# A change to a kernel

A Trainium2 kernel in raw Bass. Each change is traced through the code before it is run; then its result is given, and at the end why.

## The inputs

From the reference program:

~~~python
kernel_name = 'mk_dlrm_tower_d1_rec_r8_e760a1'
~~~

The reference program's inputs, by name, type and shape:

~~~text
dense_ctx: float32 [1024, 16]
ids: int32 [1024, 32]
tbl_0: float32 [1000, 64]
tbl_1: float32 [1000, 64]
tbl_2: float32 [1000, 64]
tbl_3: float32 [12500, 64]
tbl_4: float32 [125000, 64]
tbl_5: float32 [1250, 64]
tbl_6: float32 [1250, 64]
tbl_7: float32 [1000, 64]
tbl_8: float32 [1250, 64]
tbl_9: float32 [1250, 64]
tbl_10: float32 [1250, 64]
tbl_11: float32 [12500, 64]
tbl_12: float32 [1250, 64]
tbl_13: float32 [125000, 64]
tbl_14: float32 [12500, 64]
tbl_15: float32 [12500, 64]
tbl_16: float32 [12500, 64]
tbl_17: float32 [1250, 64]
tbl_18: float32 [1250, 64]
tbl_19: float32 [1000, 64]
tbl_20: float32 [1250, 64]
tbl_21: float32 [12500, 64]
tbl_22: float32 [1000, 64]
tbl_23: float32 [1250, 64]
tbl_24: float32 [1000, 64]
tbl_25: float32 [1250, 64]
tbl_26: float32 [12500, 64]
tbl_27: float32 [125000, 64]
tbl_28: float32 [1000, 64]
tbl_29: float32 [1250, 64]
tbl_30: float32 [1250, 64]
tbl_31: float32 [1250, 64]
W_top1: float32 [512, 512]
b_top1: float32 [512]
W_top2: float32 [512, 256]
b_top2: float32 [256]
W_top3: float32 [256, 1]
L0_rec_w: float32 [496, 64, 64]
~~~

## The kernel

This version passes the check below. Lines that stand in the diff are not repeated here, as marked.

~~~python
from contextlib import ExitStack
import concourse.bass as bass
from concourse import mybir
FIELDS, EMBED, BATCH, DENSE = 32, 64, 1024, 16
PAIRS = FIELDS * (FIELDS - 1) // 2
P = 128
COLS = 512
# ... lines 8 to 80 stand in the diff
    u32 = mybir.dt.uint32
    ALU = mybir.AluOpType
    ACT = mybir.ActivationFunctionType
    ctx = ExitStack()
    with ctx:
        def sb(name, shape, dt=f32):
            return ctx.enter_context(nc.sbuf_tensor(name, shape, dt))
        def ps(name, shape):
            return ctx.enter_context(nc.psum_tensor(name, shape, f32))
        def sem(name):
            return ctx.enter_context(nc.semaphore(name))
# ... lines 92 to 101 stand in the diff
        ys = sb("ys", [1, BATCH])
        wt1 = sb("wt1", [P, BLOCKS, H1])
        wt2 = sb("wt2", [P, H1 // P, H2])
        wt3 = sb("wt3", [P, H2 // P])
        b1 = sb("b1", [P, H1 // P])
# ... lines 107 to 133 stand in the diff
        summed = sem("summed")
        z_ready = sem("z_ready")
# ... lines 136 to 169 stand in the diff
            sp.dma_start(out, ys[:]).then_inc(y_stored, 16)
            sp.wait_ge(y_stored, 16)
        @block.gpsimd
        def _(pool):
            pool.wait_ge(ids_loaded, 16)
            def gather(h, j, c, f):
                if not c and not f:
                    used = j + 1 - ROWS_RING
                    if h == 0 and table_slot <= j < ROWS_RING:
                        used = (j - table_slot) // 2 + 1
                    pool.wait_ge(transposed, nth(h, used, COUPLES))
                n = ((h * COUPLES + j) * CHUNKS + c) * 2 + f
                pool.indirect_dma_start(
                    rows[:, j % ROWS_RING, c, f * EMBED:(f + 1) * EMBED], None, tables[2 * j + f],
                    bass.IndirectOffsetOnAxis(ap=idx[:, n:n + 1].bitcast(u32), axis=0),
# ... lines 185 to 193 stand in the diff
                else:
                    gather(*step)
        @block.scalar
        def _(act):
# ... lines 198 to 330 stand in the diff
                    pe.wait_ge(gathered[j], (h + 1) * gathers)
                else:
                    assert PASSES == 2 and j % COUPLES < AHEAD
                    pe.wait_ge(gathered[j % COUPLES], gathers)
                pe.wait_ge(x_ready, nth(h, j, COUPLES))
                for c in range(CHUNKS):
# ... lines 337 to 372 stand in the diff
                pe.wait_ge(drained, nth(h, 2 * q + 2, DUOS))
                k = q % BLOCK
                if k == 0:
# ... lines 376 to 389 stand in the diff
            pe.wait_ge(consts_loaded, 2 * 16)
            with pe.Fori(0, PASSES) as h:
                for d in range(DUOS):
                    for j in couples_at(d):
                        transpose_couple(h, j)
                    products_of_duo(h, d)
                    q = d // 2
                    if d % 2 and q > SUM_QUADS and q % SUM_QUADS:
                        for n in range(q - SUM_QUADS - 1, q - 1):
                            sum_quad(h, n)
                last = BLOCKS - 1
                buffer_is_free(h, DUOS)
# ... lines 402 to 429 stand in the diff
    import numpy as np
    import concourse.bacc as bacc
    from concourse import mybir as mb
    from concourse.bass_utils import run_bass_kernel_spmd
    w = np.asarray(inputs["L0_rec_w"])
    ids = np.asarray(inputs["ids"])
    dense = np.asarray(inputs["dense_ctx"])
    wtop1 = np.asarray(inputs["W_top1"])
    number, n = {}, 0
    for i in range(FIELDS - 1):
        for j in range(i + 1, FIELDS):
            number[i, j] = n
            n += 1
    def pair(a, b):
        i, j = ORDER[a], ORDER[b]
        return (number[i, j], w[number[i, j]]) if i < j else (number[j, i], w[number[j, i]].T)
# ... lines 446 to 464 stand in the diff
    arrays = {
        "ids_d": ids[:, ORDER].reshape(PASSES, CHUNKS, P, COUPLES, 2).transpose(2, 0, 3, 1, 4).reshape(P, -1),
        "wtiles_d": wtiles.reshape(QUADS, EMBED, QUAD * P),
        "wtop1_d": wt1,
        "btop1_d": np.asarray(inputs["b_top1"]).reshape(H1 // P, P).T,
        "wtop2_d": np.asarray(inputs["W_top2"]).reshape(H1 // P, P, H2).transpose(1, 0, 2),
        "btop2_d": np.asarray(inputs["b_top2"]).reshape(H2 // P, P).T,
        "wtop3_d": np.asarray(inputs["W_top3"]).reshape(H2 // P, P).T,
        "dense_d": dense_rows,
        "eye_d": np.eye(P, dtype=np.float32),
        "window_d": window,
        "small_ids_d": ids[:COLS, SMALL].T,
        "numbers_d": np.arange(P * K_TILES, dtype=np.float32).reshape(P, K_TILES),
    }
    for f in range(FIELDS):
        arrays[f"tbl_{f}_d"] = np.asarray(inputs[f"tbl_{f}"])
    arrays = {k: np.ascontiguousarray(v) for k, v in arrays.items()}
    nc = bacc.Bacc("TRN2", target_bir_lowering=False, num_devices=1)
    ap = {k: nc.dram_tensor(k, v.shape, mb.dt.from_np(v.dtype), kind="ExternalInput").ap()
          for k, v in arrays.items()}
    out = nc.dram_tensor("y_d", (1, BATCH), mb.dt.float32, kind="ExternalOutput").ap()
    build(nc, out, ap["ids_d"], [ap[f"tbl_{f}_d"] for f in ORDER], ap["wtiles_d"], ap["wtop1_d"],
          ap["btop1_d"], ap["wtop2_d"], ap["btop2_d"], ap["wtop3_d"], ap["dense_d"], ap["eye_d"],
          ap["window_d"], ap["small_ids_d"], ap["numbers_d"])
    r = run_bass_kernel_spmd(nc, [arrays], core_ids=[0])
    return r.results[0]["y_d"].reshape(BATCH, 1)
~~~

## The check

Each version is built for the chip and then run in the instruction-level simulator with its race detector on. The run must end, and the outputs must be finite and agree with the reference within bounds. A version can fail by a data race, a semaphore race, a deadlock, NaN or inf, wrong values, a read of memory that it has not written, or a refusal by the build. The simulator fills memory that was never written with NaN and refuses most reads of bytes that still belong to an earlier tile. The race detector takes semaphore waits and drains, with what follows from them, as order. Queue order serves between TensorE's matmuls and transposes, except in the row-tile case below; on another engine it does not order a compute instruction's write after an earlier compute instruction's read, whatever the distance. It also counts as data races, when nothing orders them, two engines on one PSUM bank and 32-partition quadrant, reads included; two matmuls from different row tiles of one tiling mode into one bank and quadrant; and two Pool instructions in which different Q7 cores both read or both write the same 16 partitions, the cores being counted from each operand's start partition. A wait on an engine's compute instruction covers its earlier compute instructions. Most reads of SBUF or PSUM bytes last written under another tensor's name are refused, padding included.

## Change 1, to the kernel above

~~~diff
--- before.py
+++ after.py
@@ -8,73 +8,85 @@
 PASSES = BATCH // COLS
 CHUNKS = COLS // P
 COUPLES = FIELDS // 2
-TILES = COUPLES * COUPLES
 QUAD = 4
-QUADS = TILES // QUAD
-DUOS = TILES // 2
 BLOCK = 16
-BLOCKS = QUADS // BLOCK
 H1, H2 = 512, 256
 MLP_DUOS = 4
-SLOTS = DUOS + MLP_DUOS
 PS_BUFS = 3
-W_RING = 4
-S_RING = 4
+RING = 4
 Q_RING = 4
-POOL_SLACK = 2.0
-APART = 5
-SECOND_FIELD = 3
-GATHER_SLACK = 4.0
-PROD_RING = 4
+ROWS_RING = 8
 SUM_QUADS = 2
-ROWS_RING = 8
-K_ROWS = 125
-K_TILES = 8
 LOOKAHEAD = 2
 AHEAD = 2
+APART = 5
+K_ROWS, K_TILES = 125, 8
 SMALL = [0, 1, 2, 7]
 ORDER = SMALL + [f for f in range(FIELDS) if f not in SMALL]
-def tile_of(t):
-    j = int(t ** 0.5 + 1e-9)
-    return t - j * j, j
+def all_tiles():
+    tiles = []
+    for a in range(0, FIELDS, 4):
+        b, c, d, first, second = a + 1, a + 2, a + 3, a // 2, a // 2 + 1
+        tiles += [(first, i, a, b) for i in range(a)]
+        tiles += [(second, i, c, d) for i in range(a)]
+        plain, special = [(second, b, c, d)], [(second, d, a, c), (second, a, c, b)]
+        tiles += special + plain if len(tiles) % 2 == 0 else plain + special
+    return tiles
+TILES = all_tiles()
+DUOS = len(TILES) // 2
+QUADS = len(TILES) // QUAD
+BLOCKS = -(-QUADS // BLOCK)
+SLOTS = DUOS + MLP_DUOS
 def first_duo(j):
-    return j * j // 2
+    return min(t for t, tile in enumerate(TILES) if tile[0] >= j) // 2
+def last_q_duo(j):
+    return max(t for t, tile in enumerate(TILES) if j in (tile[2] // 2, tile[3] // 2)) // 2
+def last_x_duo(j):
+    return max(t for t, tile in enumerate(TILES) if tile[1] // 2 == j) // 2
 def couples_at(d):
     at = {j: max(0, first_duo(j) - LOOKAHEAD) for j in range(AHEAD, COUPLES)}
     for n in range(AHEAD):
         at[COUPLES + n] = DUOS - 4 * (AHEAD - n)
     return [j for j in at if at[j] == d]
+def slot_of(q):
+    return q % QUADS % RING
+def uses(slot):
+    return (QUADS - slot + RING - 1) // RING
+def quad_before(q):
+    return q - RING if q < QUADS else max(n for n in range(QUADS) if n % RING == slot_of(q))
+def buffer_of(slot):
+    return slot % PS_BUFS * 2
+def nth(h, n, per_pass):
+    return h * per_pass + (per_pass + n)
 def pool_order():
-    GATHER, LOW, QUAD_US, MLP_US, START, SLACK = 1.04, 1.25, 2.9, 22.0, 22.0, POOL_SLACK
+    gather_us, low_us, quad_us, mlp_us, start = 1.04, 1.25, 2.9, 22.0, 22.0
+    margin_low, margin_gather = 2.0, 4.0
     def at(h, q):
-        return START + QUAD_US * q + (QUADS * QUAD_US + MLP_US) * h
+        return start + quad_us * q + (QUADS * quad_us + mlp_us) * h
     gathers = [(h, j, c, f) for h in range(PASSES) for j in range(AHEAD * (h == 0), COUPLES)
                for c in range(CHUNKS) for f in range(2)]
     def spare(now):
-        least, n = 1e9, 0
-        for h, j, c, f in gathers:
-            n += 1
+        least = 1e9
+        for n, (h, j, c, f) in enumerate(gathers):
             if c == CHUNKS - 1 and f:
                 early = (first_duo(j) - LOOKAHEAD) / 2 if j >= AHEAD else -6
-                least = min(least, at(h, early) - GATHER_SLACK - now - n * GATHER)
+                least = min(least, at(h, early) - margin_gather - now - (n + 1) * gather_us)
         return least
-    order, now, next_quad = [], 0.0, (0, S_RING)
-    while gathers or next_quad[0] < PASSES:
-        h, q = next_quad
-        if h < PASSES and now + LOW > at(h, q) - SLACK:
-            next_quad = (h, q + 1) if q + 1 < QUADS else (h + 1, 0)
-        elif h < PASSES and now >= at(h, q - S_RING) + 2 and spare(now) > LOW:
+    order, now, quad = [], 0.0, RING
+    while gathers or quad < PASSES * QUADS:
+        h, q = divmod(quad, QUADS)
+        if h < PASSES and now + low_us > at(h, q) - margin_low:
+            quad += 1
+        elif h < PASSES and now >= at(h, q - RING) + 2 and spare(now) > low_us:
             order.append((h, q))
-            now += LOW
-            next_quad = (h, q + 1) if q + 1 < QUADS else (h + 1, 0)
+            now += low_us
+            quad += 1
         elif gathers:
             order.append(gathers.pop(0))
-            now += GATHER
+            now += gather_us
         else:
             now += 0.5
     return order
-def nth(h, n, per_pass):
-    return h * per_pass + (per_pass + n)
 def build(nc, out, ids, tables, wtiles, wtop1, btop1, wtop2, btop2, wtop3, dense_rows, eye, ones,
           small_ids, row_numbers):
     f32, f32r, i32 = mybir.dt.float32, mybir.dt.float32r, mybir.dt.int32
@@ -92,10 +104,10 @@
         rows = sb("rows", [P, ROWS_RING, CHUNKS, 2 * EMBED])
         xs = sb("xs", [P, FIELDS, COLS], f32r)
         qs = sb("qs", [P, Q_RING, COLS])
-        wraw = sb("wraw", [P, W_RING, QUAD * P])
-        whigh = sb("whigh", [P, S_RING, QUAD * P], f32r)
-        wlow = sb("wlow", [P, S_RING, QUAD * P], f32r)
-        prod = sb("prod", [P, PROD_RING * QUAD, COLS])
+        wraw = sb("wraw", [P, RING, QUAD * P])
+        whigh = sb("whigh", [P, RING, QUAD * P], f32r)
+        wlow = sb("wlow", [P, RING, QUAD * P], f32r)
+        prod = sb("prod", [P, RING * QUAD, COLS])
         zs = sb("zs", [P, BLOCKS, COLS])
         h1s = sb("h1s", [P, H1 // P, COLS])
         h2s = sb("h2s", [P, H2 // P, COLS])
@@ -107,27 +119,27 @@
         b2 = sb("b2", [P, H2 // P])
         idx = sb("idx", [P, PASSES * COUPLES * CHUNKS * 2], i32)
         ident = sb("ident", [P, P])
+        window = sb("window", [P, 62])
         first_ids = h1s[:, :, :].bitcast(i32)
         numbers = sb("numbers", [P, K_TILES])
         table_slot = ROWS_RING - 2 * AHEAD
-        window = sb("window", [P, 62])
         pbuf = ps("pbuf", [P, 2 * PS_BUFS, COLS])
         zacc = ps("zacc", [P, COLS])
         tps = ps("tps", [P, COLS])
         ids_loaded = sem("ids_loaded")
+        numbers_loaded = sem("numbers_loaded")
+        small_loaded = [sem(f"small_loaded{n}") for n in range(2 * AHEAD)]
         consts_loaded = sem("consts_loaded")
         mlp_loaded = sem("mlp_loaded")
-        numbers_loaded = sem("numbers_loaded")
-        small_loaded = [sem(f"small_loaded{n}") for n in range(2 * AHEAD)]
         one_hot = sem("one_hot")
         looked_up = sem("looked_up")
         gathered = [sem(f"gathered{j}") for j in range(COUPLES)]
-        raw_loaded = [sem(f"raw_loaded{s}") for s in range(W_RING)]
+        raw_loaded = [sem(f"raw_loaded{s}") for s in range(RING)]
         transposed = sem("transposed")
         x_high = sem("x_high")
         x_ready = sem("x_ready")
         w_high = sem("w_high")
-        w_ready = [sem(f"w_ready{s}") for s in range(S_RING)]
+        w_ready = [sem(f"w_ready{s}") for s in range(RING)]
         products = sem("products")
         drained = sem("drained")
         mlp_drained = sem("mlp_drained")
@@ -136,34 +148,39 @@
         dense_loaded = sem("dense_loaded")
         y_stored = sem("y_stored")
         def wait_low(eng, h, q):
-            eng.wait_ge(w_ready[q % S_RING], nth(h, q // S_RING + 1, QUADS // S_RING))
+            past, of = divmod(q, QUADS)
+            per_pass = uses(slot_of(q))
+            eng.wait_ge(w_ready[slot_of(q)], nth(h, past * per_pass + of // RING + 1, per_pass))
+        def table_of(n):
+            return rows[0:K_ROWS, table_slot + n, :, :].rearrange("p a b -> p (a b)")
+        def transposed_bank(prologue, j):
+            return zacc if prologue and j % 2 else tps
         block = ctx.enter_context(nc.Block())
         @block.sync
         def _(sp):
+            def load_quad(q):
+                for half in range(2):
+                    sp.dma_start(wraw[EMBED * half:EMBED * (half + 1), slot_of(q), :],
+                                 wtiles[q % QUADS]).then_inc(raw_loaded[slot_of(q)], 16)
             sp.dma_start(idx[:], ids).then_inc(ids_loaded, 16)
             sp.dma_start(numbers[:], row_numbers).then_inc(numbers_loaded, 16)
-            def load_quad(q):
-                for half in range(2):
-                    sp.dma_start(wraw[EMBED * half:EMBED * (half + 1), q % W_RING, :],
-                                 wtiles[q % QUADS]).then_inc(raw_loaded[q % W_RING], 16)
             for n in range(2 * AHEAD):
                 sp.dma_start(first_ids[:, n, :], small_ids[n:n + 1].to_broadcast([P, COLS])
                              ).then_inc(small_loaded[n], 16)
-                sp.dma_start(rows[0:K_ROWS, table_slot + n, :, :].rearrange("p a b -> p (a b)"),
-                             tables[n].rearrange("(p t) e -> p (t e)", t=K_TILES)
+                sp.dma_start(table_of(n), tables[n].rearrange("(p t) e -> p (t e)", t=K_TILES)
                              ).then_inc(small_loaded[n], 16)
-            for q in range(W_RING):
+            for q in range(RING):
                 load_quad(q)
             sp.dma_start(ident[:], eye).then_inc(consts_loaded, 16)
             sp.dma_start(window[:], ones).then_inc(consts_loaded, 16)
             for to, of in ((wt1, wtop1), (wt2, wtop2), (wt3, wtop3), (b1, btop1), (b2, btop2)):
                 sp.dma_start(to[:], of).then_inc(mlp_loaded, 16)
             with sp.Fori(0, PASSES) as h:
-                for q in range(W_RING, QUADS + W_RING):
-                    wait_low(sp, h, q - W_RING)
+                for q in range(RING, QUADS + RING):
+                    wait_low(sp, h, quad_before(q))
                     load_quad(q)
                     if q == 8:
-                        sp.wait_ge(products, nth(h, DUOS + 2 - SLOTS, SLOTS))
+                        sp.wait_ge(products, nth(h, 2 - MLP_DUOS, SLOTS))
                         sp.dma_start(zs[:], dense_rows[bass.ds(h, 1)].rearrange("o p b c -> (o p) b c")
                                      ).then_inc(dense_loaded, 16)
             sp.wait_ge(mlp_drained, MLP_DUOS * (PASSES + 1))
@@ -185,9 +202,9 @@
                 ).then_inc(gathered[j], 16)
             def low_halves_of_quad(h, q):
                 pool.wait_ge(w_high, nth(h, q + 1, QUADS))
-                nc.gpsimd.tensor_tensor(wlow[:, q % S_RING, :], wraw[:, q % W_RING, :],
-                                        whigh[:, q % S_RING, :].bitcast(f32), ALU.subtract
-                                        ).then_inc(w_ready[q % S_RING], 1)
+                nc.gpsimd.tensor_tensor(wlow[:, slot_of(q), :], wraw[:, slot_of(q), :],
+                                        whigh[:, slot_of(q), :].bitcast(f32), ALU.subtract
+                                        ).then_inc(w_ready[slot_of(q)], 1)
             for step in pool_order():
                 if len(step) == 2:
                     low_halves_of_quad(*step)
@@ -198,133 +215,153 @@
             act.sem_inc(w_high, QUADS)
             act.sem_inc(x_high, COUPLES)
             act.sem_inc(mlp_drained, MLP_DUOS)
-            def duos_before(n):
-                return n if n > 0 else n - MLP_DUOS
             def high_halves_of_quad(h, q):
-                slot = q % W_RING
-                act.wait_ge(raw_loaded[slot], h * (32 * QUADS // W_RING) + 32 * (q // W_RING + 1))
-                act.wait_ge(products, nth(h, duos_before(2 * (q - S_RING) + 2), SLOTS))
-                nc.scalar.activation(whigh[:, q % S_RING, :], wraw[:, slot, :], ACT.Copy).then_inc(w_high, 1)
-            def high_halves_of_couple(h, j):
+                past, of = divmod(q, QUADS)
+                n = past * uses(slot_of(q)) + of // RING + 1
+                act.wait_ge(raw_loaded[slot_of(q)], h * (32 * uses(slot_of(q))) + 32 * n)
+                if q >= RING:
+                    act.wait_ge(products, nth(h, 2 * quad_before(q) + 2, SLOTS))
+                nc.scalar.activation(whigh[:, slot_of(q), :], wraw[:, slot_of(q), :], ACT.Copy
+                                     ).then_inc(w_high, 1)
+            def high_halves_of_couple(h, j, prologue=False):
                 past, of = divmod(j, COUPLES)
                 act.wait_ge(transposed, nth(h, j + 1, COUPLES))
-                if j >= Q_RING:
-                    act.wait_ge(drained, nth(h, first_duo(j - Q_RING + 1) + 1, DUOS))
-                else:
-                    act.wait_ge(drained, nth(h, 0, DUOS))
-                nc.scalar.activation(qs[:, j % Q_RING, :], tps[:], ACT.Copy)
-                last = ((COUPLES - 1) ** 2 + min(2 * of + 1, 2 * COUPLES - 2)) // 2 + 1
-                act.wait_ge(products, nth(h, last + (past - 1) * SLOTS, SLOTS))
+                act.wait_ge(drained, nth(h, last_q_duo(j - Q_RING) + 1 if j >= Q_RING else 0, DUOS))
+                bank = transposed_bank(prologue, j)
+                nc.scalar.activation(qs[:, j % Q_RING, :], bank[:], ACT.Copy)
+                act.wait_ge(products, nth(h, last_x_duo(of) + 1 + (past - 1) * SLOTS, SLOTS))
                 for f in range(2):
                     a = EMBED * f
-                    done = nc.scalar.activation(xs[a:a + EMBED, 2 * of + f, :], tps[a:a + EMBED, :], ACT.Copy)
+                    done = nc.scalar.activation(xs[a:a + EMBED, 2 * of + f, :], bank[a:a + EMBED, :], ACT.Copy)
                 done.then_inc(x_high, 1)
             def relu_duo(h, n, to, bias):
                 act.wait_ge(products, nth(h, DUOS + n + 1, SLOTS))
                 for m in range(2):
-                    at = (DUOS + n) % PS_BUFS * 2 + m
-                    done = nc.scalar.activation(to[:, m, :], pbuf[:, at, :], ACT.Relu, bias=bias[:, m:m + 1])
+                    done = nc.scalar.activation(to[:, m, :], pbuf[:, buffer_of(DUOS + n) + m, :],
+                                                ACT.Relu, bias=bias[:, m:m + 1])
                 done.then_inc(mlp_drained, 1)
-            for q in range(S_RING - 1):
+            for q in range(RING - 1):
                 high_halves_of_quad(0, q)
             for j in range(AHEAD):
-                high_halves_of_couple(0, j)
-            high_halves_of_quad(0, S_RING - 1)
+                high_halves_of_couple(0, j, prologue=True)
+            high_halves_of_quad(0, RING - 1)
             act.wait_ge(mlp_loaded, 5 * 16)
             with act.Fori(0, PASSES) as h:
-                for q in range(S_RING, QUADS + S_RING):
-                    for d in (2 * (q - S_RING), 2 * (q - S_RING) + 1):
-                        for j in couples_at(d):
-                            high_halves_of_couple(h, j)
+                for d in range(DUOS):
+                    for j in couples_at(d):
+                        high_halves_of_couple(h, j)
+                    if d % 2 and d // 2 + RING < QUADS:
+                        high_halves_of_quad(h, d // 2 + RING)
+                for q in range(QUADS, QUADS + RING):
                     high_halves_of_quad(h, q)
                 relu_duo(h, 0, h1s[:, 0:2, :], b1[:, 0:2])
                 relu_duo(h, 1, h1s[:, 2:4, :], b1[:, 2:4])
                 relu_duo(h, 2, h2s, b2)
                 act.wait_ge(products, nth(h, SLOTS, SLOTS))
-                nc.scalar.activation(ys[:, bass.ds(h * COLS, COLS)], pbuf[0:1, (SLOTS - 1) % PS_BUFS * 2, :],
+                nc.scalar.activation(ys[:, bass.ds(h * COLS, COLS)], pbuf[0:1, buffer_of(SLOTS - 1), :],
                                      ACT.Copy).then_inc(mlp_drained, 1)
         @block.vector
         def _(dve):
             dve.sem_inc(x_ready, COUPLES)
-            for slot in range(S_RING):
-                dve.sem_inc(w_ready[slot], QUADS // S_RING)
+            for slot in range(RING):
+                dve.sem_inc(w_ready[slot], uses(slot))
             dve.sem_inc(drained, DUOS)
             dve.sem_inc(z_ready, BLOCKS)
+            def one_hot_of_field(n):
+                dve.wait_ge(small_loaded[n], 2 * 16)
+                for t in range(K_TILES):
+                    if n >= 2 and n % 2 == 0 and t == K_TILES - 1:
+                        dve.wait_ge(transposed, nth(0, n // 2 - 1 + 1, COUPLES))
+                    elif n >= 1:
+                        dve.wait_ge(looked_up, (n - 1) * K_TILES + t + 1 - (n - 1) // 2)
+                    nc.vector.tensor_scalar(prod[0:K_ROWS, t, :], first_ids[0:K_ROWS, n, :],
+                                            numbers[0:K_ROWS, t:t + 1], None, ALU.is_equal
+                                            ).then_inc(one_hot, 1)
             def low_halves_of_quad(h, q):
                 dve.wait_ge(w_high, nth(h, q + 1, QUADS))
-                nc.vector.tensor_tensor(wlow[:, q % S_RING, :], wraw[:, q % W_RING, :],
-                                        whigh[:, q % S_RING, :].bitcast(f32), ALU.subtract).then_inc(w_ready[q % S_RING], 1)
-            def low_halves_of_fields(h, j, fields=(0, 1)):
+                nc.vector.tensor_tensor(wlow[:, slot_of(q), :], wraw[:, slot_of(q), :],
+                                        whigh[:, slot_of(q), :].bitcast(f32), ALU.subtract
+                                        ).then_inc(w_ready[slot_of(q)], 1)
+            def low_halves_of_fields(h, j, fields=(0, 1), prologue=False):
                 dve.wait_ge(x_high, nth(h, j + 1, COUPLES))
                 for f in fields:
                     a, b = EMBED * f, EMBED * (1 - f)
                     i = (2 * j + f) % FIELDS
-                    done = nc.vector.tensor_tensor(xs[b:b + EMBED, i, :], tps[a:a + EMBED, :],
+                    done = nc.vector.tensor_tensor(xs[b:b + EMBED, i, :],
+                                                   transposed_bank(prologue, j)[a:a + EMBED, :],
                                                    xs[a:a + EMBED, i, :].bitcast(f32), ALU.subtract)
                 if 1 in fields:
                     done.then_inc(x_ready, 1)
-            on_pool_quads = {step for step in pool_order() if len(step) == 2}
-            def on_pool(h, q):
-                h, q = h + q // QUADS, q % QUADS
-                return (h, q) in on_pool_quads
             def multiply_duo(h, d):
                 dve.wait_ge(products, nth(h, d + 1, SLOTS))
-                dve.wait_ge(summed, nth(h, d // 2 + 1 - PROD_RING, QUADS))
-                at, to = d % PS_BUFS * 2, d % (2 * PROD_RING) * 2
-                ja, jb = tile_of(2 * d)[1] % Q_RING, tile_of(2 * d + 1)[1] % Q_RING
-                if ja == jb:
-                    q = qs[:, ja:ja + 1, :].to_broadcast([P, 2, COLS])
-                    nc.vector.tensor_tensor(prod[:, to:to + 2, :], pbuf[:, at:at + 2, :], q,
-                                            ALU.mult).then_inc(drained, 1)
+                dve.wait_ge(summed, nth(h, max(0, d // 2 - RING + 1), QUADS))
+                at, to = buffer_of(d), slot_of(d // 2) * QUAD + d % 2 * 2
+                lower, upper = [[tile[k] for tile in TILES[2 * d:2 * d + 2]] for k in (2, 3)]
+                slots = [x // 2 % Q_RING for x in lower]
+                if all(u == x + 1 for x, u in zip(lower, upper)) and slots[0] == slots[1]:
+                    q = qs[:, slots[0]:slots[0] + 1, :].to_broadcast([P, 2, COLS])
+                    done = nc.vector.tensor_tensor(prod[:, to:to + 2, :], pbuf[:, at:at + 2, :], q, ALU.mult)
+                elif all(u == x + 1 for x, u in zip(lower, upper)):
+                    for n in range(2):
+                        done = nc.vector.tensor_tensor(prod[:, to + n, :], pbuf[:, at + n, :],
+                                                       qs[:, slots[n], :], ALU.mult)
                 else:
-                    nc.vector.tensor_tensor(prod[:, to, :], pbuf[:, at, :], qs[:, ja, :], ALU.mult)
-                    nc.vector.tensor_tensor(prod[:, to + 1, :], pbuf[:, at + 1, :], qs[:, jb, :],
-                                            ALU.mult).then_inc(drained, 1)
+                    assert slots[1] == slots[0] + 1
+                    nc.vector.tensor_tensor(prod[0:EMBED, to:to + 2, :], pbuf[0:EMBED, at:at + 2, :],
+                                            qs[0:EMBED, slots[0]:slots[0] + 2, :], ALU.mult)
+                    for n in range(2):
+                        a = upper[n] % 2 * EMBED
+                        done = nc.vector.tensor_tensor(prod[EMBED:P, to + n, :], pbuf[EMBED:P, at + n, :],
+                                                       qs[a:a + EMBED, upper[n] // 2 % Q_RING, :], ALU.mult)
+                done.then_inc(drained, 1)
             def keep_block(h, b):
-                dve.wait_ge(summed, nth(h, BLOCK * (b + 1), QUADS))
+                dve.wait_ge(summed, nth(h, min(BLOCK * (b + 1), QUADS), QUADS))
                 if b == 0:
                     dve.wait_ge(dense_loaded, h * 16 + 16)
                 nc.vector.tensor_tensor(zs[:, b, :], zacc[:], zs[:, b, :], ALU.add).then_inc(z_ready, 1)
             dve.wait_ge(numbers_loaded, 16)
-            def one_hot_of_field(n):
-                dve.wait_ge(small_loaded[n], 2 * 16)
-                for t in range(K_TILES):
-                    if n and n % 2 == 0 and t == K_TILES - 1:
-                        dve.wait_ge(transposed, nth(0, n // 2, COUPLES))
-                    elif n:
-                        dve.wait_ge(looked_up, (n - 1) * K_TILES + t + 1 - (n - 1) // 2)
-                    nc.vector.tensor_scalar(prod[0:K_ROWS, t, :], first_ids[0:K_ROWS, n, :],
-                                            numbers[0:K_ROWS, t:t + 1], None, ALU.is_equal).then_inc(one_hot, 1)
             one_hot_of_field(0)
+            one_hot_of_field(1)
             low_halves_of_quad(0, 0)
-            one_hot_of_field(1)
-            for j in range(AHEAD):
-                if j + 1 < AHEAD:
-                    one_hot_of_field(2 * j + 2)
-                low_halves_of_fields(0, j)
-                if j + 1 < AHEAD:
-                    one_hot_of_field(2 * j + 3)
-            for q in range(1, S_RING):
+            one_hot_of_field(2)
+            low_halves_of_fields(0, 0, prologue=True)
+            one_hot_of_field(3)
+            low_halves_of_quad(0, 1)
+            low_halves_of_fields(0, 1, prologue=True)
+            for q in range(2, RING):
                 low_halves_of_quad(0, q)
+            on_pool = {step for step in pool_order() if len(step) == 2}
             for h in range(PASSES):
                 for d in range(DUOS):
                     for j in {0: couples_at(0), 1: []}.get(d, couples_at(d - 1)):
                         low_halves_of_fields(h, j, (0,) if j >= APART else (0, 1))
-                    for j in couples_at(d - SECOND_FIELD):
+                    for j in couples_at(d - LOOKAHEAD - 1):
                         if j >= APART:
                             low_halves_of_fields(h, j, (1,))
                     multiply_duo(h, d)
-                    q = d // 2 + S_RING
-                    if d % 2 and not on_pool(h, q):
+                    q = d // 2 + RING
+                    if d % 2 and q < QUADS and (h, q) not in on_pool:
                         low_halves_of_quad(h, q)
-                    if d // 2 >= BLOCK and d % (2 * BLOCK) == 3:
-                        keep_block(h, d // 2 // BLOCK - 1)
+                    if d > 2 * BLOCK and d % (2 * BLOCK) == 3:
+                        keep_block(h, d // (2 * BLOCK) - 1)
+                for q in range(RING):
+                    if (h + 1, q) not in on_pool:
+                        low_halves_of_quad(h, QUADS + q)
                 keep_block(h, BLOCKS - 1)
         @block.tensor
         def _(pe):
             pe.sem_inc(transposed, COUPLES)
             pe.sem_inc(products, SLOTS)
             pe.sem_inc(summed, QUADS)
+            def look_up_couple(j):
+                for f in range(2):
+                    n = 2 * j + f
+                    for t in range(K_TILES):
+                        pe.wait_ge(one_hot, n * K_TILES + t + 1)
+                        done = nc.tensor.matmul(transposed_bank(True, j)[EMBED * f:EMBED * (f + 1), :],
+                                                table_of(n)[:, t * EMBED:(t + 1) * EMBED],
+                                                prod[0:K_ROWS, t, :], start=(t == 0), stop=(t == K_TILES - 1))
+                        done.then_inc(transposed if f and t == K_TILES - 1 else looked_up, 1)
             def transpose_couple(h, j):
                 gathers = 16 * 2 * CHUNKS
                 if j < COUPLES:
@@ -337,36 +374,24 @@
                     done = nc.tensor.transpose(tps[:, c * P:(c + 1) * P], rows[:, j % ROWS_RING, c, :], ident[:])
                 done.then_inc(transposed, 1)
             def buffer_is_free(h, slot):
-                last = slot - PS_BUFS
-                if 0 <= last < DUOS:
-                    pe.wait_ge(drained, nth(h, last + 1, DUOS))
-                elif last < 0:
-                    pe.wait_ge(mlp_drained, nth(h, last + 1, MLP_DUOS))
+                before = [n for n in range(slot - SLOTS, slot) if buffer_of(n % SLOTS) == buffer_of(slot)][-1]
+                past, of = divmod(before, SLOTS)
+                if of < DUOS:
+                    pe.wait_ge(drained, nth(h, of + 1 + past * DUOS, DUOS))
                 else:
-                    pe.wait_ge(mlp_drained, nth(h, last + 1 - DUOS, MLP_DUOS))
-            def look_up_couple(j):
-                pe.wait_ge(x_ready, nth(0, j, COUPLES))
-                for f in range(2):
-                    n = 2 * j + f
-                    table = rows[0:K_ROWS, table_slot + n, :, :].rearrange("p a b -> p (a b)")
-                    for t in range(K_TILES):
-                        pe.wait_ge(one_hot, n * K_TILES + t + 1)
-                        done = nc.tensor.matmul(tps[EMBED * f:EMBED * (f + 1), :],
-                                                table[:, t * EMBED:(t + 1) * EMBED],
-                                                prod[0:K_ROWS, t, :], start=(t == 0), stop=(t == K_TILES - 1))
-                        done.then_inc(transposed if f and t == K_TILES - 1 else looked_up, 1)
+                    pe.wait_ge(mlp_drained, nth(h, of - DUOS + 1 + past * MLP_DUOS, MLP_DUOS))
             def products_of_duo(h, d):
                 if d % 2 == 0:
                     wait_low(pe, h, d // 2)
                 buffer_is_free(h, d)
                 for t in range(2 * d, 2 * d + 2):
-                    i, j = tile_of(t)
-                    if i == 2 * j:
-                        pe.wait_ge(x_ready, nth(h, j + 1, COUPLES))
+                    i = TILES[t][1]
+                    if i // 2 > max([tile[1] // 2 for tile in TILES[:t]], default=-1):
+                        pe.wait_ge(x_ready, nth(h, i // 2 + 1, COUPLES))
                     at = slice(t % QUAD * P, (t % QUAD + 1) * P)
-                    to = pbuf[:, d % PS_BUFS * 2 + t % 2, :]
-                    nc.tensor.matmul(to, whigh[:, t // QUAD % S_RING, at], xs[:, i, :], start=True, stop=False)
-                    done = nc.tensor.matmul(to, wlow[:, t // QUAD % S_RING, at], xs[:, i, :],
+                    to = pbuf[:, buffer_of(d) + t % 2, :]
+                    nc.tensor.matmul(to, whigh[:, slot_of(t // QUAD), at], xs[:, i, :], start=True, stop=False)
+                    done = nc.tensor.matmul(to, wlow[:, slot_of(t // QUAD), at], xs[:, i, :],
                                             start=False, stop=True)
                 done.then_inc(products, 1)
             def sum_quad(h, q):
@@ -376,14 +401,14 @@
                     pe.wait_ge(z_ready, nth(h, q // BLOCK, BLOCKS))
                 for g in range(QUAD):
                     done = nc.tensor.matmul(zacc[32 * g:32 * (g + 1), :], window[:, 30 - 2 * k:62 - 2 * k],
-                                            prod[:, q % PROD_RING * QUAD + g, :],
-                                            start=(k == 0), stop=(k == BLOCK - 1))
+                                            prod[:, slot_of(q) * QUAD + g, :], start=(k == 0),
+                                            stop=(k == BLOCK - 1 or q == QUADS - 1))
                 done.then_inc(summed, 1)
-            def layer(n, m, weights, inputs, kbs, first, last):
+            def layer(n, m, weights, inputs, kbs, last):
                 for kb in kbs:
-                    done = nc.tensor.matmul(pbuf[:, (DUOS + n) % PS_BUFS * 2 + m % 2, :],
+                    done = nc.tensor.matmul(pbuf[:, buffer_of(DUOS + n) + m % 2, :],
                                             weights[:, kb, m * P:(m + 1) * P], inputs[:, kb, :],
-                                            start=(kb == first), stop=(kb == last))
+                                            start=(kb == 0), stop=(kb == last))
                 return done
             for j in range(AHEAD):
                 look_up_couple(j)
@@ -402,28 +427,29 @@
                 pe.wait_ge(z_ready, nth(h, last, BLOCKS))
                 pe.wait_ge(mlp_loaded, 5 * 16)
                 for m in range(2):
-                    layer(0, m, wt1, zs, range(last), 0, last)
+                    layer(0, m, wt1, zs, range(last), last)
                 for n in range(QUADS - SUM_QUADS, QUADS):
                     sum_quad(h, n)
                 buffer_is_free(h, DUOS + 1)
                 for m in range(2, 4):
-                    layer(1, m, wt1, zs, range(last), 0, last)
+                    layer(1, m, wt1, zs, range(last), last)
                 pe.wait_ge(z_ready, nth(h, BLOCKS, BLOCKS))
                 for n in range(2):
                     for m in range(2 * n, 2 * n + 2):
-                        done = layer(n, m, wt1, zs, [last], 0, last)
+                        done = layer(n, m, wt1, zs, [last], last)
                     done.then_inc(products, 1)
                 buffer_is_free(h, DUOS + 2)
                 pe.wait_ge(mlp_drained, nth(h, 1, MLP_DUOS))
                 for m in range(2):
-                    layer(2, m, wt2, h1s, [0, 1], 0, 3)
+                    layer(2, m, wt2, h1s, [0, 1], 3)
                 pe.wait_ge(mlp_drained, nth(h, 2, MLP_DUOS))
                 for m in range(2):
-                    done = layer(2, m, wt2, h1s, [2, 3], 0, 3)
+                    done = layer(2, m, wt2, h1s, [2, 3], 3)
                 done.then_inc(products, 1)
+                buffer_is_free(h, DUOS + 3)
                 pe.wait_ge(mlp_drained, nth(h, 3, MLP_DUOS))
                 for kb in range(2):
-                    done = nc.tensor.matmul(pbuf[0:1, (SLOTS - 1) % PS_BUFS * 2, :], wt3[:, kb:kb + 1],
+                    done = nc.tensor.matmul(pbuf[0:1, buffer_of(SLOTS - 1), :], wt3[:, kb:kb + 1],
                                             h2s[:, kb, :], start=(kb == 0), stop=(kb == 1))
                 done.then_inc(products, 1)
 def kernel(**inputs):
@@ -446,19 +472,17 @@
     wtiles = np.zeros((QUADS, EMBED, QUAD, 2, EMBED), np.float32)
     wt1 = np.zeros((P, BLOCKS, H1), np.float32)
     dense_rows = np.zeros((PASSES, P, BLOCKS, COLS), np.float32)
-    for t in range(TILES):
-        i, j = tile_of(t)
+    for t, (_, i, lower, upper) in enumerate(TILES):
         q, g = t // QUAD, t % QUAD
-        for s in range(2):
-            row, b = 32 * g + 2 * (q % BLOCK) + s, q // BLOCK
-            if 2 * j + s > i:
-                n, weights = pair(i, 2 * j + s)
-                wtiles[q, :, g, s] = weights
-                wt1[row, b] = wtop1[n]
-            else:
-                wt1[row, b] = wtop1[PAIRS + j]
-                for h in range(PASSES):
-                    dense_rows[h, row, b] = dense[h * COLS:(h + 1) * COLS, j]
+        for s, partner in enumerate((lower, upper)):
+            n, weights = pair(i, partner)
+            wtiles[q, :, g, s] = weights
+            wt1[32 * g + 2 * (q % BLOCK) + s, q // BLOCK] = wtop1[n]
+    free = [32 * g + r for g in range(QUAD) for r in range(2 * (QUADS - BLOCK * (BLOCKS - 1)), 32)]
+    for n in range(DENSE):
+        wt1[free[n], BLOCKS - 1] = wtop1[PAIRS + n]
+        for h in range(PASSES):
+            dense_rows[h, free[n], BLOCKS - 1] = dense[h * COLS:(h + 1) * COLS, n]
     window = np.zeros((P, 62), np.float32)
     window[:EMBED, 30] = 1
     window[EMBED:, 31] = 1
~~~

### Trace

1. Hunks in order.
 - Constants and helpers: one `RING = 4`; `TILES` listed by `all_tiles()`; `slot_of`, `uses`, `quad_before`, `buffer_of`; `pool_order` rewritten.
 - SBUF: `prod`, `wraw`, `whigh`, `wlow` keep their sizes; `window` moves; semaphores are only re-declared.
 - `wait_low`, `table_of`, `transposed_bank` are new or altered; the second looked-up couple now goes to `zacc`.
 - SP: `load_quad` by `slot_of`, waits on `quad_before`.
 - Pool: slot names.
 - ACT: quad and couple waits, loop by duo, four next-pass quads after it.
 - DVE: prologue order, `multiply_duo` in three forms, block indices, next-pass quads at the end.
 - PE: lookup without its `x_ready` wait, `buffer_is_free` computed, `sum_quad` stop, `layer` arguments, a wait at `DUOS + 3`.
 - Host: weights per tile, dense values in free rows.

2. Tile count. Group a gives 2a + 3 tiles, so 2·112 + 24 = 248 tiles, DUOS 124, QUADS 62, BLOCKS 4, SLOTS 128. 248·2 = 496 = PAIRS. Within a group plain gives bc, bd and special gives da, dc, ac, ab: all six. Groups start at t = 0, 3, 14, 33, 60, 95, 138, 189.

3. Does the special pair always fill one duo? Before it `len(tiles)` is 0 (special at 0,1), then 11 (plain 11, special 12,13), 30 (special 30,31), 57 (58,59), and at the end 245 (246,247). The parity test aligns it. Lowers are a and c, with slots a//2%4 in {0,2} and the next one, so the `assert` holds. The upper of the first is c: `qs[0:64]` against `pbuf[64:128]`; of the second b: `qs[64:128]`. Each op has one PSUM and one SBUF input, so the VectorE limit of one PSUM tensor input is kept.

4. Weight slots. 62 % 4 = 2, so can a wrap mix counts? `uses` gives 16, 16, 15, 15. Quads 62..65 go to slots 0..3, and `quad_before` gives 60, 61, 58, 59. SP loads slot 0 once before the loop, then q = 4..60 (15) and 62: 16 per pass; slot 2 gets 6..58 (14) and 64: 15. ACT waits `h * (32 * uses) + 32 * n`, with n = 17 for q = 62: 1 + 16 loads. Both halves are included in the 32, and no later load on that semaphore starts before `wait_low`. The counts agree.

5. Overwrites in the slots. `whigh` for q waits products 2·`quad_before` + 2: 122, 124, 118, 120 for the wrap. PE waited `w_ready` before those products, so the low-half readers are done too. `wlow` is written after `w_high`. `wraw` is reloaded after `w_ready`. `if q >= RING` drops a wait only for quads 0..3 of the prologue, where nothing earlier used the slot.

6. Lookup. `pe.wait_ge(x_ready...)` is gone from it; can couple 1 overwrite a bank being read? Couple 0 writes `tps`, couple 1 `zacc`, a different bank. The transpose of couple 2 returns to `tps` after x_ready(2). `sum_quad(0)` writes `zacc` after drained 2, which DVE raises after its prologue reads of `zacc`; those followed `x_high`, so ACT's reads are covered as well. Eight banks: 6 + 1 + 1.

7. One-hot counts. Field 1 tile t waits looked_up t + 1. Field 2 waits 8 + t + 1, its last transposed 16 + 1. Field 3 waits 16 + t; 15 increments precede field 2, so 15 + t + 1 agrees. DVE order: fields 0 and 1, quad 0 (ACT's first work), field 2, halves of couple 0, field 3, quad 1, halves of couple 1, quads 2 and 3. ACT does quad 3 after both couples, whose `drained` and `products` waits are met by initial increments. No cycle. `multiply_duo(0, 0)` overwrites one-hot bytes only after x_high(2), hence after both lookups.

8. first_duo for j = 2..15 is 1, 3, 7, 11, 16, 22, 30, 38, 47, 57, 69, 81, 94, 108; prefetch is two duos earlier (j = 2 at duo 0), couples 16 and 17 at 116 and 120. DVE waits `x_high` one duo after prefetch (for j = 2 in the same duo), so before the first multiply using `qs`: j = 2 at d = 0 for duo 1, j = 15 at 107. Second fields come at +3, 123 for couple 17, within the loop; the next transpose is never nearer than +4 for j ≥ 5.

9. Overwrite of `qs` and `xs`. j = 4 waits drained of duo 0, j = 5 of duo 1, j = 6 and 7 of duo 6, j = 16 of duo 93, j = 17 of duo 94. Couples 2 and 3 of the next pass wait for the full prior pass. `xs` of couple 0 was last read at t = 218, duo 109; couple 16 waits products 110. `x_ready` on PE: t = 0 has i = 3 and waits 2; t = 11 waits 3; t = 12 waits 4; t = 245 waits 15; t = 246 waits 16. A smaller i never needs a new wait.

10. `prod` and sums. Quad q waits summed q − 3, so quad q − 4 is consumed; q < 4 waits all 62 of the prior pass. PE sums q − 3 and q − 2 after odd q: 0, 1 at q = 3, 58, 59 at q = 61, then 60, 61. Blocks 0..2 are kept at d = 35, 67, 99, where 16, 32, 48 sums have just been issued; block 3 waits 62. `sum_quad` 16 comes at q = 19, after that.

11. PSUM buffers. Slot 0 of a pass follows slot 126: mlp_drained −1 relative, three of four. Slot 1 follows 127, slot 2 follows 125, slot 124 follows 121 (drained 122), 127 follows 124. All match `buffer_of` mod 3. The `zs` reload waits products 254 in pass 1, both first-layer slots of pass 0.

12. Pool order. Can a low step stand before a gather that PE needs? It requires `now >= at(h, q - RING) + 2` and `spare(now) > low_us`, so a pending couple of the pass is due beyond quad q − 4. For (1, 0) the time is at least 214.2, while pending couples 0 or 1 would have deadline 206.4 − 4 and make `spare` negative. In the other direction gather j waits couple j − 8, long transposed by the time it appears: (1, 10) needs duo 0 of pass 1, and the gathers cannot get there before about 290 µs against 224. DVE tests membership in the same list, with (h + 1, q) for the wrap; (2, q) falls to DVE. No quad is done twice or left out.

13. Host rows. Block 3 has 14 quads, rows 28..31 of each group free: 16 = DENSE. The window adds zeros there, so `zs` holds the dense values. `pair(i, partner)` orients the weights for moving i.

14. Forecast. The riskiest new access is couple 1 in `zacc`, closed by `pe.wait_ge(drained, nth(h, 2 * q + 2, DUOS))` in `sum_quad`; next is the uneven ring wrap, closed by `quad_before` and `uses`. No fault was met, and the version is expected to pass; the remaining doubt is the long chain of Pool timing.

Verdict before the run: it passes the check (chance of passing: 87 in 100).

### Result

The version passed the check.

## Why change 1 passed

A near version deadlocked:

~~~text
DeadlockException: Deadlock detected!
simulate(): machine quiescent with 15 timeline(s) still parked — deadlock:
  Core 0: DVE waits for ACT, ACT waits for PE, PE waits for DVE.
  The program has branches, so an instruction said to be still to come may never run.
  Core 0: DVE is stuck at I-2949 (TensorTensor, kernel.py:280): w_high (Sem133) is 186 and must be >= 187. ACT I-1371 (Activation, kernel.py:224) adds 1 on each pass of its loop, and ACT is stuck in that loop at I-1867; 61 more instructions would add to it.
[cut]
~~~

From that version to this one:

~~~diff
--- before.py
+++ after.py
@@ -248,8 +248,10 @@
             act.wait_ge(mlp_loaded, 5 * 16)
             with act.Fori(0, PASSES) as h:
-                for q in range(RING, QUADS + RING):
-                    for d in (2 * (q - RING), 2 * (q - RING) + 1):
-                        for j in couples_at(d):
-                            high_halves_of_couple(h, j)
+                for d in range(DUOS):
+                    for j in couples_at(d):
+                        high_halves_of_couple(h, j)
+                    if d % 2 and d // 2 + RING < QUADS:
+                        high_halves_of_quad(h, d // 2 + RING)
+                for q in range(QUADS, QUADS + RING):
                     high_halves_of_quad(h, q)
                 relu_duo(h, 0, h1s[:, 0:2, :], b1[:, 0:2])
@@ -339,8 +341,11 @@
                     multiply_duo(h, d)
                     q = d // 2 + RING
-                    if d % 2 and (h + q // QUADS, q % QUADS) not in on_pool:
+                    if d % 2 and q < QUADS and (h, q) not in on_pool:
                         low_halves_of_quad(h, q)
                     if d > 2 * BLOCK and d % (2 * BLOCK) == 3:
                         keep_block(h, d // (2 * BLOCK) - 1)
+                for q in range(RING):
+                    if (h + 1, q) not in on_pool:
+                        low_halves_of_quad(h, QUADS + q)
                 keep_block(h, BLOCKS - 1)
         @block.tensor
~~~

The easiest place to break is the ring wrap at the end of a pass. With 62 quads and `RING` 4, quad 62 takes slot 0, so `quad_before(62)` is 60 and ACT must wait for 122 products, not the 118 that q − 4 = 58 would give.

In the near version ACT met quad 62 just after duo 117, and DVE met its low half just after `multiply_duo(h, 117)`. DVE waited on `w_high`: 62 + 62 + 63 = 187, the message's value, hence pass 1. ACT waited for 122. Before duo 120 PE transposes couple 17, and `pe.wait_ge(x_ready, nth(h, j, COUPLES))` there needs both fields of couple 16; DVE does the second only at d = 119, so products stopped at 120. Without that wait `buffer_is_free` for duo 121, which needs duo 118 drained, would have stopped them at 121, still short of 122. The cycle is the message's DVE, ACT, PE. Pass 0 got through because Pool had the low halves of quads 62 and 63; `(2, q)` is never in `pool_order`.

Here `for q in range(QUADS, QUADS + RING):` on ACT follows all couples, and DVE's `if d % 2 and q < QUADS` leaves the wrap quads until all 124 duos are multiplied. All 124 products can therefore come without them. The rule, that engines in queue order must not wait in a ring, comes from the code and the message.

The passing kernel before the change was protected by 64 quads: its wait `2 * (q - S_RING) + 2` asked only for the duo just reached.

On a chip. No chip run of this version is shown, and a pass in the simulator leaves that open.

The trace in hindsight. One figure, in step 12, is false. Step 14 put step 6's `zacc` first and the ring wrap of steps 4 and 5 next; those two derived the wrap counts and 122, 124, 118 and 120, but only as overwrite order. Step 7's "No cycle" covers the prologue alone; no step tested ACT, DVE and PE against each other at the pass end, the real risk. Step 12's "before about 290 µs" is wrong by `pool_order` itself: `spare` lets a low step in only while the last gather of (1, 10) can still end by 289.05 − 4 = 285.05 µs, so its first starts by about 276.7. The step needs only 224; 192 gathers alone take 199.7 µs, and the lows between them were not counted. The pass settles that Pool-timing doubt for the simulator. No step named a second fault.

To carry over. When a ring's slot count no longer divides the items per pass, recompute which earlier item each wrapped load waits for, and check that no engine meets that wait in its queue before the work the wait needs.
